# A change to a kernel

A Trainium2 kernel in raw Bass. Each change is traced through the code before it is run; then its result is given, and at the end why.

## The inputs

From the reference program:

~~~python
kernel_name = 'mk_dlrm_tower_d1_rec_r8_28bdd8'
~~~

The reference program's inputs, by name, type and shape:

~~~text
r_dense_t: float32 [512, 256]
ids: int32 [512, 26]
tbl_0: float32 [1250, 64]
tbl_1: float32 [12500, 64]
tbl_2: float32 [12500, 64]
tbl_3: float32 [1250, 64]
tbl_4: float32 [12500, 64]
tbl_5: float32 [1250, 64]
tbl_6: float32 [1250, 64]
tbl_7: float32 [1000, 64]
tbl_8: float32 [1250, 64]
tbl_9: float32 [1250, 64]
tbl_10: float32 [1000, 64]
tbl_11: float32 [1250, 64]
tbl_12: float32 [1250, 64]
tbl_13: float32 [1000, 64]
tbl_14: float32 [1000, 64]
tbl_15: float32 [125000, 64]
tbl_16: float32 [125000, 64]
tbl_17: float32 [1000, 64]
tbl_18: float32 [12500, 64]
tbl_19: float32 [1250, 64]
tbl_20: float32 [1250, 64]
tbl_21: float32 [1000, 64]
tbl_22: float32 [125000, 64]
tbl_23: float32 [12500, 64]
tbl_24: float32 [12500, 64]
tbl_25: float32 [1000, 64]
W_top1: float32 [768, 512]
b_top1: float32 [512]
W_top2: float32 [512, 256]
b_top2: float32 [256]
W_top3: float32 [256, 1]
L0_rec_Wd: float32 [128, 256]
L0_rec_gd: float32 [128]
L0_rec_bd: float32 [128]
L0_rec_Ws: float32 [128, 64]
L0_rec_gs: float32 [128]
L0_rec_bs: float32 [128]
L0_rec_Wsi: float32 [32, 26]
L0_rec_gsi: float32 [32]
L0_rec_bsi: float32 [32]
L0_rec_Wl: float32 [512, 528]
L0_rec_gl: float32 [512]
L0_rec_bl: float32 [512]
~~~

## The kernel

This version passes the check below. Parts that the changes do not touch are left out, as marked.

~~~python
from contextlib import ExitStack
import numpy as np
import concourse.bass as bass
from concourse import mybir
ALU = mybir.AluOpType
ACT = mybir.ActivationFunctionType
AX_X = mybir.AxisListType.X
F32 = mybir.dt.float32
BF16 = mybir.dt.bfloat16
I32 = mybir.dt.int32
P = 128
EPS = 1e-5
B = 512
NF = 26
D = 64
E = 128
PR = 32
DENSE = 256
OUT = 512
KEPT = 384
H1 = 512
H2 = 256
GROUP = 128
NG = B // GROUP
TILES = GROUP * NF // P
PAIRS = TILES // 2
HALF = TILES // 2
QS = 16
QUARTERS = GROUP // QS
ITEMS = PR + 2
SLOTS = QS // 2
NZ = GROUP // 2
KC = PR // 8
ROW_ONE, ROW_S, ROW_XS = 32, 64, 96
ROWS_X = ROW_XS + 1
def span(tile):
    k = tile % HALF
    return P * k // NF, (P * k + P - 1) // NF
SPANS = [span(k)[1] - span(k)[0] + 1 for k in range(HALF)]
AT = [sum(SPANS[:k]) for k in range(HALF)]
NSPAN = sum(SPANS)
def pieces(tile):
    lo, hi = span(tile)
    base = (tile // HALF) * (HALF * P // NF)
    out = []
    for q in range(QUARTERS):
        a, b = max(base + lo, QS * q), min(base + hi, QS * q + QS - 1)
        if a <= b:
            out.append((q, (a - QS * q) * PR, (b - a + 1) * PR, (AT[tile % HALF] + a - base - lo) * PR))
    return out
LAST_PAIR = [((QS * NF * (q + 1) - 1) // P) // 2 for q in range(QUARTERS)]
FIRST_TILE = [QS * NF * q // P for q in range(QUARTERS)]
STEPS = NG * PAIRS
T_AHEAD, U_AHEAD = 4, 2
NORM_LAG, GRAM_LAG, COPY_LAG = 1, 2, 3
def due(step, lag):
    g, j = divmod(step - lag, PAIRS)
    return [(g, q) for q in range(QUARTERS) if LAST_PAIR[q] == j and 0 <= g < NG]
def gram_entry(p, k):
    i, c = p % PR, 4 * k + p // PR
    return None if i == c else (i, c) if i > c else (PR - 1 - i, PR - 1 - c)
NTU, NPY = 3, 3
def wait_if_any(eng, semaphore, value):
    if value > 0:
        eng.wait_ge(semaphore, value)
def dlrm_tower(nc, t):
    ctx = ExitStack()
    with ctx:
        def sb(name, shape, dt=F32):
            return ctx.enter_context(nc.sbuf_tensor(name, shape, dt))
        def pb(name, shape):
            return ctx.enter_context(nc.psum_tensor(name, shape, F32))
        def sem(name):
            return ctx.enter_context(nc.semaphore(name))
        index_parts = sb("index_parts", [P, NG * TILES + HALF], I32)
        ids, bases = index_parts[:, 0:NG * TILES], index_parts[:, NG * TILES:]
        rows_at = sb("rows_at", [P, 2, HALF], I32)
        emb = sb("emb", [P, TILES, D])
        embT = sb("embT", [P, PAIRS, P])
        proj = sb("proj", [P, PAIRS, 2, E])
        junk = sb("junk", [P, 2, E])
# ... lines 82 to 84 left out
        ysq = sb("ysq", [P, 2, QS, PR])
        y_ms = sb("y_ms", [P, QUARTERS, QS])
        y_sd = sb("y_sd", [P, QUARTERS, QS])
        y_r = sb("y_r", [P, QUARTERS, QS])
        T = sb("T", [P, GROUP, ITEMS])
        gram = sb("gram", [2 * PR, 2, ITEMS, NZ])
        zn = sb("zn", [P, KC, 2, NZ])
        zr = sb("zr", [P, KC, 2, NZ])
        zx = sb("zx", [P, 2, NZ])
# ... lines 94 to 131 left out
        wl = sb("wl", [P, KC, OUT])
        wlx = sb("wlx", [PR, OUT])
        wl5 = sb("wl5", [P, OUT])
# ... lines 135 to 151 left out
        TU = [pb(f"tu{i}", [P, 512]) for i in range(NTU)]
        PY = [pb(f"py{i}", [P, QS, PR]) for i in range(NPY)]
        PZ = pb("pz", [P, 512])
        PZv = PZ[:, 0:SLOTS * ITEMS].rearrange("p (b c) -> p b c", c=ITEMS)
        PF = pb("pf", [P, 512])
        l_ids = sem("l_ids")
# ... lines 158 to 160 left out
        l_dense = sem("l_dense")
        l_late = sem("l_late")
        rows_ready = sem("rows_ready")
        gathered = [sem(f"gathered{j}") for j in range(PAIRS)]
        consts_ready = sem("consts_ready")
        t_done = sem("t_done")
        u_done = sem("u_done")
        y_done = sem("y_done")
        z_done = sem("z_done")
        f_done = sem("f_done")
        tz_done = sem("tz_done")
        m1_done = sem("m1_done")
        m2_done = sem("m2_done")
        m3_done = sem("m3_done")
# ... lines 175 to 186 left out
        gram_ready = sem("gram_ready")
        f_sd_ready = sem("f_sd_ready")
        zT_ready = sem("zT_ready")
        h1_ready = sem("h1_ready")
        h2_ready = sem("h2_ready")
        y_ready = sem("y_ready")
# ... lines 193 to 196 left out
        zx_xs_ready = sem("zx_xs_ready")
        wl5_ready = sem("wl5_ready")
# ... lines 199 to 206 left out
        wl_ready = sem("wl_ready")
# ... lines 208 to 217 left out
        stacked = sem("stacked")
        turned = sem("turned")
        merged = sem("merged")
# ... lines 221 to 223 left out
        def _(sp):
            sp.dma_start(index_parts[:, :], t["index_parts"]).then_inc(l_ids, 16)
            sp.dma_start(proj_w[:, :], t["proj_w"]).then_inc(l_proj, 16)
            sp.dma_start(bias9[:, 0:E], t["bs"].partition_broadcast(9)).then_inc(l_nine, 16)
            sp.dma_start(sel9[:, :, :], t["sel9"]).then_inc(l_nine, 16)
            sp.wait_ge(gathered[0], 32)
            for dst, src in ((wl, "wl"), (wlx, "wlx"), (gb, "gb"), (sel, "sel"), (gbsi, "gbsi"), (mask, "mask"),
                             (glbl, "glbl"), (w1, "w1"), (b1, "b1"), (w2, "w2"), (b2, "b2"), (w3, "w3")):
                sp.dma_start(dst[tuple(slice(None) for _ in dst.shape)], t[src]).then_inc(l_late, 16)
            sp.wait_ge(y_ready, NG)
            sp.dma_start(t["out"].rearrange("b one -> one b"), y_row[:, :]).then_inc(stored, 16)
            sp.wait_ge(stored, 16)
        @block.gpsimd
        def _(pool):
            pool.memset(eps[:, :], EPS).then_inc(consts_ready, 1)
            pool.memset(ones[:, :], 1.0).then_inc(consts_ready, 1)
            pool.wait_ge(l_ids, 16)
            def gather_half(g, half):
                if g:
                    pool.wait_ge(t_done, (g - 1) * PAIRS + (HALF + 1) // 2 + half * (HALF // 2))
                pool.tensor_tensor(rows_at[:, half, :], ids[:, g * TILES + half * HALF:g * TILES + (half + 1) * HALF],
                                   bases, ALU.add).then_inc(rows_ready, 1)
                pool.wait_ge(rows_ready, g * 2 + half + 1)
                for k in range(half * HALF, (half + 1) * HALF):
                    pool.indirect_dma_start(
                        emb[:, k, :], None, t["tables"],
                        bass.IndirectOffsetOnAxis(ap=rows_at[:, half, k - half * HALF:k - half * HALF + 1], axis=0),
                    ).then_inc(gathered[k // 2], 16)
            gather_half(0, 0)
            pool.memset(T[:, :, PR + 1:PR + 2], 1.0).then_inc(consts_ready, 1)
            pool.memset(fold[:, :, :], 0.0).then_inc(consts_ready, 1)
            pool.memset(foldx[:, :], 0.0).then_inc(consts_ready, 1)
            pool.memset(zx[:, :, :], 0.0).then_inc(consts_ready, 1)
            pool.wait_ge(consts_ready, 6)
            pool.memset(zx[ROW_ONE:ROW_ONE + 1, :, :], 1.0).then_inc(consts_ready, 1)
            pool.wait_ge(consts_ready, 7)
            gather_half(0, 1)
            for g in range(1, NG):
                gather_half(g, 0)
                gather_half(g, 1)
        @block.tensor
        def _(pe):
            def transposes(g, j):
                pe.wait_ge(gathered[j], g * 32 + 32)
                wait_if_any(pe, proj_ready, g * PAIRS + j + 1 - NTU)
                pe.transpose(TU[(PAIRS * g + j) % NTU][:, 0:P], emb[:, 2 * j:2 * j + 2, :].rearrange("p t d -> p (t d)"),
                             ident).then_inc(t_done, 1)
            def project(g, j):
                pe.wait_ge(embT_ready, g * PAIRS + j + 1)
                pe.matmul(TU[(PAIRS * g + j) % NTU][:, P:P + 2 * E], embT[:, j, :], proj_w[:, P:],
                          start=True, stop=True).then_inc(u_done, 1)
            def combine(g, j):
                pe.wait_ge(proj_ready, g * PAIRS + j + 1)
                for tile in (2 * j, 2 * j + 1):
                    if g == 0 and tile < HALF:
                        pe.wait_ge(wbd_ready, tile + 1)
                    for q, col, n, at in pieces(tile):
                        if tile == FIRST_TILE[q]:
                            wait_if_any(pe, T_ready, g * QUARTERS + q + 1 - NPY)
                            pe.matmul(PY[(QUARTERS * g + q) % NPY][:, :, :].rearrange("p b c -> p (b c)"), bias_l[:, :],
                                      bias_r[:, :, :].rearrange("p b c -> p (b c)"),
                                      start=True, stop=False, skip_group_check=True)
                        mm = pe.matmul(PY[(QUARTERS * g + q) % NPY][:, :, :].rearrange("p b c -> p (b c)")[:, col:col + n],
                                       proj[:, j, tile % 2, :],
                                       wbd[:, :, :].rearrange("p b c -> p (b c)")[:, at:at + n],
                                       start=False, stop=col + n == QS * PR, skip_group_check=True)
                mm.then_inc(y_done, 1)
            def gram_products(g, q):
                pe.wait_ge(T_ready, g * QUARTERS + q + 1)
                if q == 0:
                    pe.wait_ge(xcol_ready, g + 1)
                wait_if_any(pe, gram_ready, g * QUARTERS + q)
                for s in range(QS):
                    h, b = s % 2, s // 2
                    of = T[:, QS * q + s, 0:ITEMS]
                    mm = pe.matmul(PZ[PR * h:PR * h + PR, ITEMS * b:ITEMS * (b + 1)], of[:, 0:PR], of,
                                   start=True, stop=True)
                mm.then_inc(z_done, 1)
            def flat_layer(g):
                pe.wait_ge(merged, g + 1)
                pe.wait_ge(zx_xs_ready, g + 1)
                wait_if_any(pe, y_ready, g)
                for k in range(KC):
                    pe.matmul(PF[:, :], zn[:, k, :, :].rearrange("p h b -> p (h b)"), wl[:, k, :],
                              start=(k == 0), stop=False)
                pe.matmul(PF[:, :], zx[0:ROWS_X, :, :].rearrange("p h b -> p (h b)"), wl5[0:ROWS_X, :],
                          start=False, stop=True).then_inc(f_done, 1)
            def z_transposes(g):
                pe.wait_ge(znorm_ready, g + 1)
                for c in range(KEPT // P):
                    mm = pe.transpose(PF[:, P * c:P * c + P], znorm[:, P * c:P * c + P], ident)
                mm.then_inc(tz_done, 1)
            def mlp1(g):
                pe.wait_ge(zT_ready, g + 1)
                for m in range(H1 // P):
                    for n, c in enumerate((3, 4, 0, 1, 2)):
                        rhs = zT[:, c, :] if c < 3 else denseT[:, c - 3, bass.ds(g * GROUP, GROUP)]
                        mm = pe.matmul(PF[:, P * m:P * m + P], w1[:, c, P * m:P * m + P], rhs,
                                       start=(n == 0), stop=(n == 4))
                mm.then_inc(m1_done, 1)
            def mlp2(g):
                pe.wait_ge(h1_ready, g + 1)
                for m in range(H2 // P):
                    for c in range(H1 // P):
                        mm = pe.matmul(PF[:, P * m:P * m + P], w2[:, c, P * m:P * m + P], h1[:, c, :],
                                       start=(c == 0), stop=(c == H1 // P - 1))
                mm.then_inc(m2_done, 1)
            def mlp3(g):
                pe.wait_ge(h2_ready, g + 1)
                for c in range(H2 // P):
                    mm = pe.matmul(PF[0:1, 0:GROUP], w3[:, c:c + 1], h2[:, c, :],
                                   start=(c == 0), stop=(c == H2 // P - 1))
                mm.then_inc(m3_done, 1)
            def before(g, step):
                if step == 5:
                    flat_layer(g)
                if step == 7:
                    z_transposes(g)
                if step == 8:
                    mlp1(g)
                if step == 10:
                    mlp2(g)
                if step == 11:
                    mlp3(g)
            def bias_sums():
                pe.wait_ge(wsi_ready, 1)
                pe.matmul(PZ[0:9, 0:PR], ones[0:NF, :], wsi_rows[0:NF, 0, :], start=True, stop=True).then_inc(sc_done, 1)
            def x_projected():
                pe.wait_ge(wd_ready, 1)
                pe.wait_ge(l_dense, 32)
                for g in range(NG):
                    for c in range(DENSE // P):
                        mm = pe.matmul(PF[:, E * g:E * g + E], denseT[:, c, GROUP * g:GROUP * (g + 1)], wdT[:, c, :],
                                       start=(c == 0), stop=(c == DENSE // P - 1))
                mm.then_inc(x_done, 1)
            def x_transposes():
                pe.wait_ge(x_rows_ready, 1)
                for g in range(NG):
                    mm = pe.transpose(PF[:, GROUP * g:GROUP * (g + 1)], x_rows[:, g, :], ident)
                mm.then_inc(xt_done, 1)
            def x_sums():
                pe.wait_ge(xT_ready, 1)
                pe.matmul(PF[0:1, :], ones[:, 0:1], xT[:, :], start=True, stop=True).then_inc(xs_done, 1)
            def folded_weights():
                pe.wait_ge(fold_ready, 1)
                pe.wait_ge(xs_ready, 1)
                for k in range(KC):
                    pe.matmul(PF[0:ROWS_X, :], fold[:, k, :], wl[:, k, :], start=(k == 0), stop=False)
                pe.matmul(PF[0:ROWS_X, :], foldx[:, :], wlx[:, :], start=False, stop=True).then_inc(w5_done, 1)
            pe.wait_ge(consts_ready, 2)
            pe.wait_ge(l_proj, 16)
# ... lines 375 to 381 left out
            pe.wait_ge(bias_ready, 1)
            for pair in range(2, T_AHEAD):
                transposes(0, pair)
            for step in range(STEPS + PAIRS):
                g, j = divmod(step, PAIRS)
                if step < STEPS:
                    combine(g, j)
                if step + U_AHEAD < STEPS:
                    project(*divmod(step + U_AHEAD, PAIRS))
                if step + T_AHEAD < STEPS:
                    transposes(*divmod(step + T_AHEAD, PAIRS))
                if step == 0:
                    x_transposes()
                if step == 3:
                    x_sums()
                if step == 8:
                    folded_weights()
                if g:
                    before(g - 1, j)
                for group, quarter in due(step, GRAM_LAG):
                    gram_products(group, quarter)
                if step == PAIRS:
                    pe.wait_ge(wl5_ready, 1)
                    pe.wait_ge(wl_ready, KC)
        @block.scalar
        def _(act):
            act.dma_start(comb_w[:, :], t["comb_w"]).then_inc(l_comb, 16)
            act.dma_start(wdT[:, :, :], t["wdT"]).then_inc(l_dense, 16)
            act.dma_start(denseT[:, :, :], t["denseT"]).then_inc(l_dense, 16)
            def embT_copy(g, j):
                act.wait_ge(t_done, g * PAIRS + j + 1)
                act.activation(embT[:, j, :], TU[(PAIRS * g + j) % NTU][:, 0:P], ACT.Copy).then_inc(embT_ready, 1)
            def u_spread(g, j):
                act.wait_ge(u_done, g * PAIRS + j + 1)
                for i in range(2):
                    a = act.activation(junk[:, i, :], TU[(PAIRS * g + j) % NTU][:, P + E * i:P + E * (i + 1)], ACT.Square,
                                       scale=float(E) ** -0.5, accum_out=u_ms[:, j, i:i + 1])
                a.then_inc(u_ms_ready, 1)
                act.wait_ge(u_ms_ready, g * PAIRS + j + 1)
                act.activation(u_sd[:, j, :], u_ms[:, j, :], ACT.Sqrt, bias=eps[:, :]).then_inc(u_sd_ready, 1)
            def y_square(g, q):
                act.wait_ge(y_done, g * PAIRS + LAST_PAIR[q] + 1)
                act.activation(ysq[:, q % 2, :, :], PY[(QUARTERS * g + q) % NPY][:, :, :], ACT.Square,
                               scale=float(PR) ** -0.5).then_inc(ysq_ready, 1)
            def y_spread(g, q):
                act.wait_ge(y_ms_ready, g * QUARTERS + q + 1)
                act.activation(y_sd[:, q, :], y_ms[:, q, :], ACT.Sqrt, bias=eps[:, :]).then_inc(y_sd_ready, 1)
            def gram_copy(g, q):
                act.wait_ge(z_done, g * QUARTERS + q + 1)
                wait_if_any(act, stacked, 2 * g - 2)
                act.activation(gram[:, g % 2, :, SLOTS * q:SLOTS * (q + 1)], PZv[0:2 * PR].rearrange("p b c -> p c b"),
                               ACT.Copy).then_inc(gram_ready, 1)
            def x_columns(g):
                wait_if_any(act, z_done, g * QUARTERS)
                act.activation(T[:, :, PR], xT[:, bass.ds(g * GROUP, GROUP)], ACT.Copy).then_inc(xcol_ready, 1)
            def before(g, step):
                if step == 3:
                    wait_if_any(act, f_done, g)
                    act.activation(zx[ROW_XS:ROW_XS + 1, :, :].rearrange("p h b -> p (h b)"),
                                   xs[ROW_XS:ROW_XS + 1, g, :, :].rearrange("p h b -> p (h b)"),
                                   ACT.Copy).then_inc(zx_xs_ready, 1)
                if step == 6:
                    act.wait_ge(f_mv_ready, g + 1)
                    act.activation(f_sd[:, :], f_mv[:, 1:2], ACT.Sqrt, bias=eps[:, :]).then_inc(f_sd_ready, 1)
                if step == 7:
                    act.wait_ge(tz_done, g + 1)
                    for c in range(KEPT // P):
                        a = act.activation(zT[:, c, :].rearrange("p (b h) -> p h b", h=2),
                                           PF[:, P * c:P * c + P].rearrange("p (h b) -> p h b", h=2),
                                           ACT.Identity, scale=glbl[:, 0, c:c + 1], bias=glbl[:, 1, c:c + 1])
                    a.then_inc(zT_ready, 1)
                if step == 9:
                    act.wait_ge(m1_done, g + 1)
                    for m in range(H1 // P):
                        a = act.activation(h1[:, m, :], PF[:, P * m:P * m + P], ACT.Relu, bias=b1[:, m:m + 1])
                    a.then_inc(h1_ready, 1)
                if step == 10:
                    act.wait_ge(m2_done, g + 1)
                    for m in range(H2 // P):
                        a = act.activation(h2[:, m, :], PF[:, P * m:P * m + P], ACT.Relu, bias=b2[:, m:m + 1])
                    a.then_inc(h2_ready, 1)
                if step == 12:
                    act.wait_ge(m3_done, g + 1)
                    act.activation(y_row[0:1, bass.ds(g * GROUP, GROUP)], PF[0:1, 0:GROUP],
                                   ACT.Copy).then_inc(y_ready, 1)
            def x_spread():
                act.wait_ge(x_done, 1)
                for g in range(NG):
                    a = act.activation(xsq[:, g, :], PF[:, E * g:E * g + E], ACT.Square, scale=float(E) ** -0.5,
                                       accum_out=x_ms[:, g:g + 1])
                a.then_inc(x_ms_ready, 1)
                act.wait_ge(x_ms_ready, 1)
                act.activation(x_sd[:, :], x_ms[:, :], ACT.Sqrt, bias=eps[:, :]).then_inc(x_sd_ready, 1)
            def x_scaled():
                act.wait_ge(xt_done, 1)
                act.activation(xT[:, :], PF[:, :], ACT.Identity, scale=gdbd[:, 0:1],
                               bias=gdbd[:, 1:2]).then_inc(xT_ready, 1)
            act.wait_ge(consts_ready, 2)
# ... lines 480 to 485 left out
            u_spread(0, 1)
            for pair in range(2, T_AHEAD):
                embT_copy(0, pair)
            for step in range(STEPS + PAIRS):
                g, j = divmod(step, PAIRS)
                if step == PAIRS:
                    act.wait_ge(l_late, 16 * 12)
                    act.wait_ge(consts_ready, 7)
                for group, quarter in due(step, COPY_LAG):
                    gram_copy(group, quarter)
                for group, quarter in due(step, 0):
                    y_square(group, quarter)
                if step + U_AHEAD < STEPS:
                    u_spread(*divmod(step + U_AHEAD, PAIRS))
                if step + T_AHEAD < STEPS:
                    embT_copy(*divmod(step + T_AHEAD, PAIRS))
                for group, quarter in due(step, 0):
                    y_spread(group, quarter)
                if step == 1:
                    x_scaled()
                if j == 2 and g < NG:
                    x_columns(g)
                if step == 4:
                    act.wait_ge(xs_done, 1)
                    act.activation(xs[ROW_XS:ROW_XS + 1, :, :, :].rearrange("p g h b -> p g b h"),
                                   PF[0:1, :].rearrange("p (g b h) -> p g b h", g=NG, h=2),
                                   ACT.Copy).then_inc(xs_ready, 1)
                if step == 10:
                    act.wait_ge(w5_done, 1)
                    act.activation(wl5[0:ROWS_X, :], PF[0:ROWS_X, :], ACT.Copy).then_inc(wl5_ready, 1)
                if g:
                    before(g - 1, j)
        @block.vector
        def _(dve):
            steps = [0]
            def chain(ins):
                steps[0] += 1
                ins.then_inc(dve_setup, 1)
                dve.wait_ge(dve_setup, steps[0])
            def centre(w, m, n):
                chain(dve.tensor_reduce(m, w, AX_X, ALU.add))
                chain(dve.tensor_scalar(m, m, -1.0 / n, None, ALU.mult))
                bc = m.unsqueeze(2).to_broadcast([*w.shape]) if len(w.shape) == 3 else m.to_broadcast([*w.shape])
                return dve.tensor_tensor(w, w, bc, ALU.add)
            def bias_parts():
                dve.wait_ge(l_nine, 32)
# ... lines 532 to 540 left out
                chain(dve.tensor_copy(bias_l[:, :], acc9[:, 0:E]))
                dve.tensor_copy(bias_r[:, :, :], acc9[:, E:].unsqueeze(1).to_broadcast([9, QS, PR])).then_inc(bias_ready, 1)
            def place(k):
                n = SPANS[k]
                dve.tensor_tensor(wbd[:, AT[k]:AT[k] + n, :], wsi_rows[:, k, :].unsqueeze(1).to_broadcast([P, n, PR]),
                                  in_span[:, AT[k]:AT[k] + n].unsqueeze(2).to_broadcast([P, n, PR]),
                                  ALU.mult).then_inc(wbd_ready, 1)
            def x_normalised():
                dve.wait_ge(x_sd_ready, 1)
                dve.reciprocal(x_r[:, :], x_sd[:, :]).then_inc(x_r_ready, 1)
                dve.wait_ge(x_r_ready, 1)
                dve.tensor_tensor(x_rows[:, :, :], PF[:, :].rearrange("p (g e) -> p g e", e=E),
                                  x_r[:, :].unsqueeze(2).to_broadcast([P, NG, E]), ALU.mult).then_inc(x_rows_ready, 1)
            def fold_weights():
                dve.wait_ge(l_late, 16 * 12)
                dve.wait_ge(consts_ready, 7)
                ga, gB, ba, bB = (gb[:, i, :] for i in range(4))
                chain(dve.tensor_tensor(gg[:, 0, :], ga, gB, ALU.mult))
                chain(dve.tensor_tensor(gg[:, 1, :], ga, bB, ALU.mult))
                chain(dve.tensor_tensor(gg[:, 2, :], gB, ba, ALU.mult))
                chain(dve.tensor_tensor(gg[:, 3, :], ba, bB, ALU.mult))
                chain(dve.tensor_tensor(fold_b[:, :, :], sel[:, 1, :, :],
                                        gg[:, 2, :].unsqueeze(2).to_broadcast([P, KC, PR]), ALU.mult))
                to = fold[:, :, ROW_S:ROW_S + PR]
                chain(dve.tensor_tensor(to, sel[:, 0, :, :], gg[:, 1, :].unsqueeze(2).to_broadcast([P, KC, PR]), ALU.mult))
                chain(dve.tensor_tensor(to, to, fold_b[:, :, :], ALU.add))
                chain(dve.tensor_scalar(fold[:, :, ROW_ONE:ROW_ONE + 1], gg[:, 3, :].unsqueeze(2), float(E), None,
                                        ALU.mult))
                chain(dve.tensor_scalar(foldx[:, 0:PR], ident[0:PR, 0:PR], gbsi[:, 0:1], None, ALU.mult))
                dve.tensor_copy(foldx[:, ROW_XS:ROW_XS + 1], gbsi[:, 1:2]).then_inc(fold_ready, 1)
            def scale_wl(k):
                dve.wait_ge(w5_done, 1)
                dve.tensor_scalar(wl[:, k, :], wl[:, k, :], gg[:, 0, k:k + 1], None, ALU.mult).then_inc(wl_ready, 1)
            def project(g, j):
                dve.wait_ge(u_sd_ready, g * PAIRS + j + 1)
                dve.reciprocal(u_r[:, j, :], u_sd[:, j, :]).then_inc(u_r_ready, 1)
                dve.wait_ge(u_r_ready, g * PAIRS + j + 1)
                for i in range(2):
                    a = dve.scalar_tensor_tensor(out=proj[:, j, i, :], in0=TU[(PAIRS * g + j) % NTU][:, P + E * i:P + E * (i + 1)],
                                                 scalar=u_r[:, j, i:i + 1], in1=gs_b,
                                                 op0=ALU.mult, op1=ALU.mult)
                a.then_inc(proj_ready, 1)
            def y_sums(g, q):
                dve.wait_ge(ysq_ready, g * QUARTERS + q + 1)
                dve.tensor_reduce(y_ms[:, q, :], ysq[:, q % 2, :, :], AX_X, ALU.add).then_inc(y_ms_ready, 1)
            def normalise(g, q):
                dve.wait_ge(y_sd_ready, g * QUARTERS + q + 1)
                dve.reciprocal(y_r[:, q, :], y_sd[:, q, :]).then_inc(y_r_ready, 1)
                dve.wait_ge(y_r_ready, g * QUARTERS + q + 1)
                dve.tensor_tensor(T[:, QS * q:QS * (q + 1), 0:PR], PY[(QUARTERS * g + q) % NPY][:, :, :],
                                  y_r[:, q, :].unsqueeze(2).to_broadcast([P, QS, PR]), ALU.mult).then_inc(T_ready, 1)
            def stack(g, h):
                dve.wait_ge(gram_ready, g * QUARTERS + QUARTERS)
                wait_if_any(dve, f_done, g)
                of = gram[PR * h:PR * h + PR, g % 2, :, :]
                for r in range(4):
                    dve.tensor_copy(zn[PR * r:PR * r + PR, :, h, :], of[:, r:PR // 2:4, :])
                    dve.tensor_copy(zr[PR * r:PR * r + PR, :, h, :], of[:, PR - 1 - r:PR // 2 - 1:-4, :])
                dve.tensor_copy(zx[0:PR, h, :], of[:, PR, :])
                dve.tensor_copy(zx[ROW_S:ROW_S + PR, h, :], of[:, PR + 1, :]).then_inc(stacked, 1)
            def merge(g):
                dve.wait_ge(stacked, 2 * g + 2)
                flat = zr[:, :, :, :].rearrange("p k h b -> p (k h b)")
                dve.stream_shuffle(flat, flat, [PR - 1 - i for i in range(PR)]).then_inc(turned, 1)
                dve.wait_ge(turned, g + 1)
                dve.copy_predicated(zn[:, :, :, :].rearrange("p k h b -> p k (h b)"),
                                    mask[:, :].unsqueeze(2).to_broadcast([P, KC, GROUP]),
                                    zr[:, :, :, :].rearrange("p k h b -> p k (h b)")).then_inc(merged, 1)
            def before(g, step):
                if step == 3:
                    stack(g, 0)
                if step == 4:
                    stack(g, 1)
                    merge(g)
                if step == 6:
                    dve.wait_ge(f_done, g + 1)
                    dve.bn_stats(f_bn[:, :], PF[:, :]).then_inc(f_bn_ready, 1)
                    dve.wait_ge(f_bn_ready, g + 1)
                    dve.bn_aggr(f_mv[:, :], f_bn[:, :]).then_inc(f_mv_ready, 1)
                if step == 7:
                    dve.wait_ge(f_sd_ready, g + 1)
                    dve.reciprocal(f_r[:, :], f_sd[:, :]).then_inc(f_r_ready, 1)
                    dve.wait_ge(f_r_ready, g + 1)
                    dve.tensor_scalar(znorm[:, :], PF[:, 0:KEPT], f_mv[:, 0:1], f_r[:, :],
                                      ALU.subtract, ALU.mult).then_inc(znorm_ready, 1)
            dve.wait_ge(l_proj, 16)
# ... lines 627 to 637 left out
            place(3)
            project(0, 1)
            x_normalised()
            for step in range(STEPS + PAIRS):
                g, j = divmod(step, PAIRS)
                for tile in (2 * step + 4, 2 * step + 5):
                    if tile < HALF:
                        place(tile)
                for group, quarter in due(step, NORM_LAG):
                    normalise(group, quarter)
                if g and j == 7:
                    before(g - 1, j)
                for group, quarter in due(step, 0):
                    y_sums(group, quarter)
                if step + U_AHEAD < STEPS:
                    project(*divmod(step + U_AHEAD, PAIRS))
                if step == 6:
                    fold_weights()
                if 10 <= step < 10 + KC:
                    scale_wl(step - 10)
                if g and j != 7:
                    before(g - 1, j)
def layouts(inputs):
    f32 = np.float32
    a = {k: np.asarray(v) for k, v in inputs.items()}
    tables = [a[f"tbl_{f}"] for f in range(NF)]
    base = np.cumsum([0] + [x.shape[0] for x in tables[:-1]]).astype(np.int32)
    row = np.arange(HALF * P)
    out = {"tables": np.concatenate(tables, axis=0)}
    ids = a["ids"].reshape(NG * TILES, P).T
    out["index_parts"] = np.concatenate([ids, base[row % NF].reshape(HALF, P).T], axis=1)
    wsT = np.zeros((2, D, 2, E), f32)
    wsT[0, :, 0] = wsT[1, :, 1] = a["L0_rec_Ws"].T
    out["proj_w"] = np.concatenate([np.eye(P, dtype=f32), wsT.reshape(P, 2 * E)], axis=1)
    in_span = np.zeros((P, NSPAN), f32)
    for k in range(HALF):
        for p in range(P):
            in_span[p, AT[k] + (P * k + p) // NF - span(k)[0]] = 1
    wsi_rows = a["L0_rec_Wsi"].T[(row % NF).reshape(HALF, P).T]
    out["comb_w"] = np.concatenate([wsi_rows.reshape(P, HALF * PR), in_span, np.tile(a["L0_rec_gs"], (P, 1)),
                                    a["L0_rec_gd"][:, None], a["L0_rec_bd"][:, None]], axis=1)
    out["bs"] = a["L0_rec_bs"]
    nine = np.arange(9)[:, None]
    sel9 = np.zeros((9, 3, E + PR), f32)
    sel9[:, :, :E] = (nine // 3 == np.arange(3))[:, :, None]
    sel9[:, :, E:] = (nine % 3 == np.arange(3))[:, :, None]
    out["sel9"] = sel9
    out["wdT"] = np.ascontiguousarray(a["L0_rec_Wd"].T.reshape(DENSE // P, P, E).transpose(1, 0, 2))
    out["denseT"] = np.ascontiguousarray(a["r_dense_t"].T.reshape(DENSE // P, P, B).transpose(1, 0, 2))
    wl_in, gsi, bsi = a["L0_rec_Wl"], a["L0_rec_gsi"], a["L0_rec_bsi"]
    wl = np.zeros((P, KC, OUT), f32)
    gb = np.zeros((P, 4, KC), f32)
    sel = np.zeros((P, 2, KC, PR), f32)
    mask = np.zeros((P, KC), np.int32)
    for p in range(P):
        for k in range(KC):
            if gram_entry(p, k):
                i, c = gram_entry(p, k)
                wl[p, k, :] = wl_in[:, (i + 1) * i // 2 + c + 1]
                gb[p, :, k] = gsi[c], gsi[i], bsi[c], bsi[i]
                sel[p, 0, k, c] = sel[p, 1, k, i] = 1
                mask[p, k] = p % PR < 4 * k + p // PR
    out |= {"wl": wl, "gb": gb, "sel": sel, "mask": mask}
    out["wlx"] = np.stack([wl_in[:, (i + 1) * i // 2] for i in range(PR)], axis=0)
    out["gbsi"] = np.stack([gsi, bsi], axis=1)
    glbl = np.stack([a["L0_rec_gl"][:KEPT], a["L0_rec_bl"][:KEPT]])
    out["glbl"] = np.ascontiguousarray(glbl.reshape(2, KEPT // P, P).transpose(2, 0, 1))
    w1 = np.concatenate([a["W_top1"][:KEPT], a["W_top1"][OUT:]], axis=0)
    out["w1"] = np.ascontiguousarray(w1.reshape(-1, P, H1).transpose(1, 0, 2))
    out["b1"] = np.ascontiguousarray(a["b_top1"].reshape(-1, P).T)
    out["w2"] = np.ascontiguousarray(a["W_top2"].reshape(-1, P, H2).transpose(1, 0, 2))
    out["b2"] = np.ascontiguousarray(a["b_top2"].reshape(-1, P).T)
    out["w3"] = np.ascontiguousarray(a["W_top3"].reshape(-1, P).T)
    return out
def kernel(**inputs):
    import concourse.bacc as bacc
    from concourse.bass_utils import run_bass_kernel_spmd
    nc = bacc.Bacc("TRN2", target_bir_lowering=False, num_devices=1)
    arrays = {f"{k}_dram": v for k, v in layouts(inputs).items()}
    t = {k[:-5]: nc.dram_tensor(k, v.shape, mybir.dt.from_np(v.dtype), kind="ExternalInput").ap()
         for k, v in arrays.items()}
    t["out"] = nc.dram_tensor("y_dram", (B, 1), F32, kind="ExternalOutput").ap()
    dlrm_tower(nc, t)
    r = run_bass_kernel_spmd(nc, [arrays], core_ids=[0])
    return r.results[0]["y_dram"]
~~~

## The check

Each version is built for the chip and then run in the instruction-level simulator with its race detector on. The run must end, and the outputs must be finite and agree with the reference within bounds. A version can fail by a data race, a semaphore race, a deadlock, NaN or inf, wrong values, a read of memory that it has not written, or a refusal by the build. The simulator fills memory that was never written with NaN and refuses most reads of bytes that still belong to an earlier tile. The race detector takes semaphore waits and drains, with what follows from them, as order. Queue order serves between TensorE's matmuls and transposes, except in the row-tile case below; on another engine it does not order a compute instruction's write after an earlier compute instruction's read, whatever the distance. It also counts as data races, when nothing orders them, two engines on one PSUM bank and 32-partition quadrant, reads included; two matmuls from different row tiles of one tiling mode into one bank and quadrant; and two Pool instructions in which different Q7 cores both read or both write the same 16 partitions, the cores being counted from each operand's start partition. A wait on an engine's compute instruction covers its earlier compute instructions. Most reads of SBUF or PSUM bytes last written under another tensor's name are refused, padding included.

## Change 1, to the kernel above

~~~diff
--- before.py
+++ after.py
@@ -59,6 +59,7 @@
 def gram_entry(p, k):
     i, c = p % PR, 4 * k + p // PR
     return None if i == c else (i, c) if i > c else (PR - 1 - i, PR - 1 - c)
+PARTS = [(h, r) for h in range(2) for r in range(4)]
 NTU, NPY = 3, 3
 def wait_if_any(eng, semaphore, value):
     if value > 0:
@@ -74,8 +75,8 @@
             return ctx.enter_context(nc.semaphore(name))
         index_parts = sb("index_parts", [P, NG * TILES + HALF], I32)
         ids, bases = index_parts[:, 0:NG * TILES], index_parts[:, NG * TILES:]
-        rows_at = sb("rows_at", [P, 2, HALF], I32)
-        emb = sb("emb", [P, TILES, D])
+        rows_at = sb("rows_at", [P, NG * TILES // HALF, HALF], I32)
+        emb = sb("emb", [P, NG * TILES, D])
         embT = sb("embT", [P, PAIRS, P])
         proj = sb("proj", [P, PAIRS, 2, E])
         junk = sb("junk", [P, 2, E])
@@ -161,7 +162,7 @@
         l_dense = sem("l_dense")
         l_late = sem("l_late")
         rows_ready = sem("rows_ready")
-        gathered = [sem(f"gathered{j}") for j in range(PAIRS)]
+        gathered = [sem(f"gathered{pair}") for pair in range(STEPS)]
         consts_ready = sem("consts_ready")
         t_done = sem("t_done")
         u_done = sem("u_done")
@@ -238,18 +239,17 @@
             pool.memset(eps[:, :], EPS).then_inc(consts_ready, 1)
             pool.memset(ones[:, :], 1.0).then_inc(consts_ready, 1)
             pool.wait_ge(l_ids, 16)
-            def gather_half(g, half):
-                if g:
-                    pool.wait_ge(t_done, (g - 1) * PAIRS + (HALF + 1) // 2 + half * (HALF // 2))
-                pool.tensor_tensor(rows_at[:, half, :], ids[:, g * TILES + half * HALF:g * TILES + (half + 1) * HALF],
-                                   bases, ALU.add).then_inc(rows_ready, 1)
-                pool.wait_ge(rows_ready, g * 2 + half + 1)
-                for k in range(half * HALF, (half + 1) * HALF):
+            def gather(tiles):
+                for k in tiles:
                     pool.indirect_dma_start(
                         emb[:, k, :], None, t["tables"],
-                        bass.IndirectOffsetOnAxis(ap=rows_at[:, half, k - half * HALF:k - half * HALF + 1], axis=0),
+                        bass.IndirectOffsetOnAxis(ap=rows_at[:, k // HALF, k % HALF:k % HALF + 1], axis=0),
                     ).then_inc(gathered[k // 2], 16)
-            gather_half(0, 0)
+            pool.tensor_tensor(rows_at[:, :, :], ids.rearrange("p (h k) -> p h k", k=HALF),
+                               bases.unsqueeze(1).to_broadcast([P, NG * TILES // HALF, HALF]),
+                               ALU.add).then_inc(rows_ready, 1)
+            pool.wait_ge(rows_ready, 1)
+            gather(range(HALF))
             pool.memset(T[:, :, PR + 1:PR + 2], 1.0).then_inc(consts_ready, 1)
             pool.memset(fold[:, :, :], 0.0).then_inc(consts_ready, 1)
             pool.memset(foldx[:, :], 0.0).then_inc(consts_ready, 1)
@@ -257,16 +257,13 @@
             pool.wait_ge(consts_ready, 6)
             pool.memset(zx[ROW_ONE:ROW_ONE + 1, :, :], 1.0).then_inc(consts_ready, 1)
             pool.wait_ge(consts_ready, 7)
-            gather_half(0, 1)
-            for g in range(1, NG):
-                gather_half(g, 0)
-                gather_half(g, 1)
+            gather(range(HALF, NG * TILES))
         @block.tensor
         def _(pe):
             def transposes(g, j):
-                pe.wait_ge(gathered[j], g * 32 + 32)
+                pe.wait_ge(gathered[g * PAIRS + j], 32)
                 wait_if_any(pe, proj_ready, g * PAIRS + j + 1 - NTU)
-                pe.transpose(TU[(PAIRS * g + j) % NTU][:, 0:P], emb[:, 2 * j:2 * j + 2, :].rearrange("p t d -> p (t d)"),
+                pe.transpose(TU[(PAIRS * g + j) % NTU][:, 0:P], emb[:, g * TILES + 2 * j:g * TILES + 2 * j + 2, :].rearrange("p t d -> p (t d)"),
                              ident).then_inc(t_done, 1)
             def project(g, j):
                 pe.wait_ge(embT_ready, g * PAIRS + j + 1)
@@ -299,30 +296,36 @@
                     mm = pe.matmul(PZ[PR * h:PR * h + PR, ITEMS * b:ITEMS * (b + 1)], of[:, 0:PR], of,
                                    start=True, stop=True)
                 mm.then_inc(z_done, 1)
-            def flat_layer(g):
-                pe.wait_ge(merged, g + 1)
-                pe.wait_ge(zx_xs_ready, g + 1)
-                wait_if_any(pe, y_ready, g)
-                for k in range(KC):
-                    pe.matmul(PF[:, :], zn[:, k, :, :].rearrange("p h b -> p (h b)"), wl[:, k, :],
-                              start=(k == 0), stop=False)
-                pe.matmul(PF[:, :], zx[0:ROWS_X, :, :].rearrange("p h b -> p (h b)"), wl5[0:ROWS_X, :],
-                          start=False, stop=True).then_inc(f_done, 1)
+            def flat_layer(g, chunks):
+                for k in chunks:
+                    if k == 0:
+                        pe.wait_ge(merged, g + 1)
+                        pe.wait_ge(zx_xs_ready, g + 1)
+                        wait_if_any(pe, y_ready, g)
+                        if g == 0:
+                            pe.wait_ge(wl5_ready, 1)
+                            pe.wait_ge(wl_ready, KC)
+                    if k < KC:
+                        mm = pe.matmul(PF[:, :], zn[:, k, :, :].rearrange("p h b -> p (h b)"), wl[:, k, :],
+                                       start=(k == 0), stop=False)
+                    else:
+                        pe.matmul(PF[:, :], zx[0:ROWS_X, :, :].rearrange("p h b -> p (h b)"), wl5[0:ROWS_X, :],
+                                  start=False, stop=True).then_inc(f_done, 1)
             def z_transposes(g):
                 pe.wait_ge(znorm_ready, g + 1)
                 for c in range(KEPT // P):
                     mm = pe.transpose(PF[:, P * c:P * c + P], znorm[:, P * c:P * c + P], ident)
                 mm.then_inc(tz_done, 1)
-            def mlp1(g):
+            def mlp1(g, columns):
                 pe.wait_ge(zT_ready, g + 1)
-                for m in range(H1 // P):
+                for m in columns:
                     for n, c in enumerate((3, 4, 0, 1, 2)):
                         rhs = zT[:, c, :] if c < 3 else denseT[:, c - 3, bass.ds(g * GROUP, GROUP)]
                         mm = pe.matmul(PF[:, P * m:P * m + P], w1[:, c, P * m:P * m + P], rhs,
                                        start=(n == 0), stop=(n == 4))
                 mm.then_inc(m1_done, 1)
             def mlp2(g):
-                pe.wait_ge(h1_ready, g + 1)
+                pe.wait_ge(h1_ready, 2 * g + 2)
                 for m in range(H2 // P):
                     for c in range(H1 // P):
                         mm = pe.matmul(PF[:, P * m:P * m + P], w2[:, c, P * m:P * m + P], h1[:, c, :],
@@ -334,16 +337,22 @@
                     mm = pe.matmul(PF[0:1, 0:GROUP], w3[:, c:c + 1], h2[:, c, :],
                                    start=(c == 0), stop=(c == H2 // P - 1))
                 mm.then_inc(m3_done, 1)
-            def before(g, step):
-                if step == 5:
-                    flat_layer(g)
-                if step == 7:
+            def last_layers(g, since):
+                if since == 8:
+                    flat_layer(g, (0, 1))
+                if since == 9:
+                    flat_layer(g, (2, 3))
+                if since == 10:
+                    flat_layer(g, (4,))
+                if since == 12:
                     z_transposes(g)
-                if step == 8:
-                    mlp1(g)
-                if step == 10:
+                if since == 14:
+                    mlp1(g, (0, 1))
+                if since == 15:
+                    mlp1(g, (2, 3))
+                if since == 17:
                     mlp2(g)
-                if step == 11:
+                if since == 19:
                     mlp3(g)
             def bias_sums():
                 pe.wait_ge(wsi_ready, 1)
@@ -382,7 +391,7 @@
             pe.wait_ge(bias_ready, 1)
             for pair in range(2, T_AHEAD):
                 transposes(0, pair)
-            for step in range(STEPS + PAIRS):
+            for step in range(STEPS + 2 * PAIRS):
                 g, j = divmod(step, PAIRS)
                 if step < STEPS:
                     combine(g, j)
@@ -396,13 +405,10 @@
                     x_sums()
                 if step == 8:
                     folded_weights()
-                if g:
-                    before(g - 1, j)
                 for group, quarter in due(step, GRAM_LAG):
                     gram_products(group, quarter)
-                if step == PAIRS:
-                    pe.wait_ge(wl5_ready, 1)
-                    pe.wait_ge(wl_ready, KC)
+                for group in range(NG):
+                    last_layers(group, step - PAIRS * (group + 1))
         @block.scalar
         def _(act):
             act.dma_start(comb_w[:, :], t["comb_w"]).then_inc(l_comb, 16)
@@ -428,39 +434,39 @@
                 act.activation(y_sd[:, q, :], y_ms[:, q, :], ACT.Sqrt, bias=eps[:, :]).then_inc(y_sd_ready, 1)
             def gram_copy(g, q):
                 act.wait_ge(z_done, g * QUARTERS + q + 1)
-                wait_if_any(act, stacked, 2 * g - 2)
+                wait_if_any(act, stacked, g - 1)
                 act.activation(gram[:, g % 2, :, SLOTS * q:SLOTS * (q + 1)], PZv[0:2 * PR].rearrange("p b c -> p c b"),
                                ACT.Copy).then_inc(gram_ready, 1)
             def x_columns(g):
                 wait_if_any(act, z_done, g * QUARTERS)
                 act.activation(T[:, :, PR], xT[:, bass.ds(g * GROUP, GROUP)], ACT.Copy).then_inc(xcol_ready, 1)
-            def before(g, step):
-                if step == 3:
+            def last_layers(g, since):
+                if since == 3:
                     wait_if_any(act, f_done, g)
                     act.activation(zx[ROW_XS:ROW_XS + 1, :, :].rearrange("p h b -> p (h b)"),
                                    xs[ROW_XS:ROW_XS + 1, g, :, :].rearrange("p h b -> p (h b)"),
                                    ACT.Copy).then_inc(zx_xs_ready, 1)
-                if step == 6:
+                if since == 11:
                     act.wait_ge(f_mv_ready, g + 1)
                     act.activation(f_sd[:, :], f_mv[:, 1:2], ACT.Sqrt, bias=eps[:, :]).then_inc(f_sd_ready, 1)
-                if step == 7:
+                if since == 12:
                     act.wait_ge(tz_done, g + 1)
                     for c in range(KEPT // P):
                         a = act.activation(zT[:, c, :].rearrange("p (b h) -> p h b", h=2),
                                            PF[:, P * c:P * c + P].rearrange("p (h b) -> p h b", h=2),
                                            ACT.Identity, scale=glbl[:, 0, c:c + 1], bias=glbl[:, 1, c:c + 1])
                     a.then_inc(zT_ready, 1)
-                if step == 9:
-                    act.wait_ge(m1_done, g + 1)
-                    for m in range(H1 // P):
+                if since in (15, 16):
+                    act.wait_ge(m1_done, 2 * g + since - 14)
+                    for m in range(2 * (since - 15), 2 * (since - 14)):
                         a = act.activation(h1[:, m, :], PF[:, P * m:P * m + P], ACT.Relu, bias=b1[:, m:m + 1])
                     a.then_inc(h1_ready, 1)
-                if step == 10:
+                if since == 18:
                     act.wait_ge(m2_done, g + 1)
                     for m in range(H2 // P):
                         a = act.activation(h2[:, m, :], PF[:, P * m:P * m + P], ACT.Relu, bias=b2[:, m:m + 1])
                     a.then_inc(h2_ready, 1)
-                if step == 12:
+                if since == 20:
                     act.wait_ge(m3_done, g + 1)
                     act.activation(y_row[0:1, bass.ds(g * GROUP, GROUP)], PF[0:1, 0:GROUP],
                                    ACT.Copy).then_inc(y_ready, 1)
@@ -486,7 +492,7 @@
             u_spread(0, 1)
             for pair in range(2, T_AHEAD):
                 embT_copy(0, pair)
-            for step in range(STEPS + PAIRS):
+            for step in range(STEPS + 2 * PAIRS):
                 g, j = divmod(step, PAIRS)
                 if step == PAIRS:
                     act.wait_ge(l_late, 16 * 12)
@@ -503,7 +509,7 @@
                     y_spread(group, quarter)
                 if step == 1:
                     x_scaled()
-                if j == 2 and g < NG:
+                if j == 2 and step < STEPS:
                     x_columns(g)
                 if step == 4:
                     act.wait_ge(xs_done, 1)
@@ -513,8 +519,8 @@
                 if step == 10:
                     act.wait_ge(w5_done, 1)
                     act.activation(wl5[0:ROWS_X, :], PF[0:ROWS_X, :], ACT.Copy).then_inc(wl5_ready, 1)
-                if g:
-                    before(g - 1, j)
+                for group in range(NG):
+                    last_layers(group, step - PAIRS * (group + 1))
         @block.vector
         def _(dve):
             steps = [0]
@@ -589,35 +595,42 @@
                 dve.wait_ge(y_r_ready, g * QUARTERS + q + 1)
                 dve.tensor_tensor(T[:, QS * q:QS * (q + 1), 0:PR], PY[(QUARTERS * g + q) % NPY][:, :, :],
                                   y_r[:, q, :].unsqueeze(2).to_broadcast([P, QS, PR]), ALU.mult).then_inc(T_ready, 1)
-            def stack(g, h):
-                dve.wait_ge(gram_ready, g * QUARTERS + QUARTERS)
+            def stack(g, samples, parts, signal):
+                dve.wait_ge(gram_ready, g * QUARTERS + (samples.stop + SLOTS - 1) // SLOTS)
                 wait_if_any(dve, f_done, g)
-                of = gram[PR * h:PR * h + PR, g % 2, :, :]
-                for r in range(4):
-                    dve.tensor_copy(zn[PR * r:PR * r + PR, :, h, :], of[:, r:PR // 2:4, :])
-                    dve.tensor_copy(zr[PR * r:PR * r + PR, :, h, :], of[:, PR - 1 - r:PR // 2 - 1:-4, :])
-                dve.tensor_copy(zx[0:PR, h, :], of[:, PR, :])
-                dve.tensor_copy(zx[ROW_S:ROW_S + PR, h, :], of[:, PR + 1, :]).then_inc(stacked, 1)
+                for h, r in parts:
+                    of = gram[PR * h:PR * h + PR, g % 2, :, samples]
+                    dve.tensor_copy(zn[PR * r:PR * r + PR, :, h, samples], of[:, r:PR // 2:4, :])
+                    a = dve.tensor_copy(zr[PR * r:PR * r + PR, :, h, samples], of[:, PR - 1 - r:PR // 2 - 1:-4, :])
+                    if r == 3:
+                        dve.tensor_copy(zx[0:PR, h, samples], of[:, PR, :])
+                        a = dve.tensor_copy(zx[ROW_S:ROW_S + PR, h, samples], of[:, PR + 1, :])
+                if signal:
+                    a.then_inc(stacked, 1)
             def merge(g):
-                dve.wait_ge(stacked, 2 * g + 2)
+                dve.wait_ge(stacked, g + 1)
                 flat = zr[:, :, :, :].rearrange("p k h b -> p (k h b)")
                 dve.stream_shuffle(flat, flat, [PR - 1 - i for i in range(PR)]).then_inc(turned, 1)
                 dve.wait_ge(turned, g + 1)
                 dve.copy_predicated(zn[:, :, :, :].rearrange("p k h b -> p k (h b)"),
                                     mask[:, :].unsqueeze(2).to_broadcast([P, KC, GROUP]),
                                     zr[:, :, :, :].rearrange("p k h b -> p k (h b)")).then_inc(merged, 1)
-            def before(g, step):
-                if step == 3:
-                    stack(g, 0)
-                if step == 4:
-                    stack(g, 1)
+            def last_layers(g, since):
+                if g < NG - 1 and 3 <= since < 7:
+                    stack(g, slice(0, NZ), PARTS[2 * (since - 3):2 * (since - 2)], since == 6)
+                if g == NG - 1:
+                    if since in (0, 1):
+                        stack(g, slice(0, NZ - 2 * SLOTS), PARTS[4 * since:4 * since + 4], False)
+                    if since == 3:
+                        stack(g, slice(NZ - 2 * SLOTS, NZ), PARTS, True)
+                if since == 7:
                     merge(g)
-                if step == 6:
+                if since == 11:
                     dve.wait_ge(f_done, g + 1)
                     dve.bn_stats(f_bn[:, :], PF[:, :]).then_inc(f_bn_ready, 1)
                     dve.wait_ge(f_bn_ready, g + 1)
                     dve.bn_aggr(f_mv[:, :], f_bn[:, :]).then_inc(f_mv_ready, 1)
-                if step == 7:
+                if since == 12:
                     dve.wait_ge(f_sd_ready, g + 1)
                     dve.reciprocal(f_r[:, :], f_sd[:, :]).then_inc(f_r_ready, 1)
                     dve.wait_ge(f_r_ready, g + 1)
@@ -638,15 +651,16 @@
             place(3)
             project(0, 1)
             x_normalised()
-            for step in range(STEPS + PAIRS):
+            for step in range(STEPS + 2 * PAIRS):
                 g, j = divmod(step, PAIRS)
                 for tile in (2 * step + 4, 2 * step + 5):
                     if tile < HALF:
                         place(tile)
                 for group, quarter in due(step, NORM_LAG):
                     normalise(group, quarter)
-                if g and j == 7:
-                    before(g - 1, j)
+                for group in range(NG):
+                    if step - PAIRS * (group + 1) == 12:
+                        last_layers(group, 12)
                 for group, quarter in due(step, 0):
                     y_sums(group, quarter)
                 if step + U_AHEAD < STEPS:
@@ -655,8 +669,9 @@
                     fold_weights()
                 if 10 <= step < 10 + KC:
                     scale_wl(step - 10)
-                if g and j != 7:
-                    before(g - 1, j)
+                for group in range(NG):
+                    if step - PAIRS * (group + 1) != 12:
+                        last_layers(group, step - PAIRS * (group + 1))
 def layouts(inputs):
     f32 = np.float32
     a = {k: np.asarray(v) for k, v in inputs.items()}
~~~

### Trace

**Step 1. Inventory.**
- `PARTS` is new: eight (h, r) pairs.
- `rows_at` becomes [128, 8, 13] and `emb` becomes [128, 104, 64]. `gathered` grows from 13 to 52 semaphores.
- Pool: one add over all indices, then `gather(tiles)`. The waits on `t_done` are gone.
- PE `transposes`: new semaphore and `emb` index.
- PE `flat_layer(g, chunks)`: bank PF in three pieces. The `wl5_ready` and `wl_ready` waits move inside it.
- PE `mlp1(g, columns)`: two halves of PF, `m1_done` twice per group. `mlp2` waits `h1_ready` 2g+2.
- `before` becomes `last_layers(g, since)` on three engines, with 78 loop steps.
- Scalar: `gram_copy` waits `stacked` g-1, and h1 is written in two halves from PF.
- Vector: `stack` takes samples and parts, and `stacked` counts one per group.

**Step 2. Constants.** TILES = 26, PAIRS = 13, HALF = 13, NG = 4, STEPS = 52, QUARTERS = 8, NZ = 64, SLOTS = 8. `LAST_PAIR` = 1, 3, 4, 6, 8, 9, 11, 12.

**Step 3. Gathers.** Does each transpose meet its own tiles? k = 0 gives `rows_at[:, 0, 0]` and `gathered[0]`. k = 12 and 13 both raise `gathered[6]`, at rows (0, 12) and (1, 0). k = 103 gives row (7, 12) and `gathered[51]`. PE at (3, 12) waits `gathered[51]` for 32 and reads tiles 102 and 103. Both DMAs must deliver all 16 increments to reach 32, so no partial count passes. The add takes int32 [128, 8, 13] operands, `bases` broadcast over eight halves, and Pool waits `rows_ready` 1 before using the offsets. The removed `t_done` waits protected reuse of `emb` and `rows_at`; each place is now written once. Closed.

**Step 4. Space.** `emb` grows by 19,968 B and `rows_at` by 312 B per partition. Some declarations are left out, so no exact total can be formed. The large visible items (`emb` 26,624, T 17,408, `gram` 17,408, `proj` 13,312, `wl` 8,192) leave wide room under about 208 KiB. The 39 added semaphores sit within the 256 on the core, of which some are reserved.

**Step 5. Gram buffer reuse.** `gram_copy(g, q)` overwrites half g % 2, last read by `stack(g - 2)`. `stacked` reaches g-1 when groups 0..g-2 are stacked. For g = 2 it waits for 1, raised at since 6 of group 0 (step 19), before the copy at step 30. Closed by `wait_if_any(act, stacked, g - 1)`.

**Step 6. Stack pieces.** For groups 0 to 2, since 3..6 takes `PARTS[0:2]`, `[2:4]`, `[4:6]`, `[6:8]`, all after `gram_ready` 8g+8. The last part is (1, 3), so the signalled copy is the final zx copy. For group 3, samples 0..47 wait for 24 + 55 // 8 = 30 and samples 48..63 for 32. Quarter 5 is copied at step 39 + 9 + 3 = 51 and quarter 7 at 54, ahead of since 0 (52) and since 3 (55). Quarters 6 and 7 go to samples 48..63, disjoint from what since 0 and 1 read. Each copy has one SBUF input, and every start partition is a multiple of 32.

Could a new write to `zn` or `zr` meet a read from the previous group? `wait_if_any(dve, f_done, g)` stands behind `flat_layer(g - 1)`, which itself waited for `merged`. That covers the PE reads and the `copy_predicated` read. `merge` then waits `stacked` g+1.

**Step 7. Flat layer in three pieces.** Group 0 runs at steps 21, 22 and 23. Does another PE write to PF fall between them? `folded_weights` is at step 8, and intervening matmuls go to TU, PY and PZ. k = 0 has `start`, the zx product has `stop`, so the sum is kept. For the next group, `mlp3(g)` is at since 19, which is since 6 of g+1, and its copy is at since 7. `flat_layer(g + 1)` at since 8 waits `y_ready` g+1. Weights are covered by the two waits inside `g == 0`. Closed.

**Step 8. Norm and transposes.** `bn_stats` waits `f_done`; `znorm` is made at since 12; `z_transposes` waits `znorm_ready`; the Scalar read waits `tz_done`. Vector runs since 12 early in its step, after Scalar's `f_sd` of the step before. No cycle appears. The last event is group 3's since 20, step 72, inside 78.

**Step 9. The h1 exchange.** PF is one 2 KiB bank over 128 partitions. For group 0:
- PE, step 27: `mlp1(0, (0, 1))` writes PF columns 0..255; `m1_done` becomes 1.
- PE, step 28: `mlp1(0, (2, 3))` writes PF columns 256..511. Its only own wait is `pe.wait_ge(zT_ready, g + 1)`, met since step 25.
- Scalar, step 28: `act.wait_ge(m1_done, 2 * g + since - 14)` waits for 1, then reads PF columns 0..255 in two activations.

Columns are disjoint, but is the bank free? The Trainium skill's PSUM page says TensorE writing and ScalarE reading one bank and quadrant at once raise a collision even at disjoint columns; bank and quadrant must be guarded, not addresses.

**Step 10. Could another wait order the pair?** The Scalar read must finish before the second half starts, or start after it. The first needs PE to wait on a Scalar instruction at or after the h1 activations. Those activations are last in Scalar's step 28. PE's waits before its second half are `proj_ready` for pair 28, `embT_ready` for pair 30 (issued by Scalar in step 26), `proj_ready` for transposing pair 32 (value 30), and gram waits for quarters already due. `proj_ready` 30 rests on `u_sd_ready` 30, issued in step 27. None rests on `h1_ready`. The second needs Scalar to wait `m1_done` 2 or a later increment of PE's matmuls or transposes; it waits `m1_done` 2 only at since 16, and for nothing later of PE's before these reads. `mlp2` waits `h1_ready` 2g+2, but that is after the second `mlp1` half. The pair is open in every group: steps 28, 41, 54 and 67.

**Step 11. The other half.** At since 16 Scalar waits `m1_done` 2g+2 and reads columns 256..511; PE's next PF write is `mlp2`, after `h1_ready` 2g+2. That half is ordered, so values would come out right were there no collision.

**Step 12. Weighing.** Gathers, stacking, the split flat layer and the loop lengths close. The fault is PE's `mlp1(g, (2, 3))` writing bank PF while Scalar's first h1 activations read it, with no semaphore path either way. It follows from the program's waits rather than from timing, so the race detector should report it at group 0. No earlier build fault or deadlock was found. The forecast is a data race on a PSUM bank.

Verdict before the run: it fails with a data race (chance of passing: 4 in 100).

### Result

The version failed with a data race.

~~~text
PsumBankConflict: PSUM bank conflict (core 0): Activation READ(pf) and the earlier PE WRITE(pf) both use PSUM bank 7, partitions 0-31, and nothing orders them: the earlier instruction is PE instruction #456 and engine Activation is only synchronized with PE instructions through #446.
Prior Instruction I-1057 :  PE Matmult out=[dt.float32@pf_set+384:[[512, 128], [1, 128]]] in=[dt.float32@zT_set+256:[[384, 128], [1, 128]], dt.float32@w1_set+1408:[[2560, 128], [1, 128]]] start_tensor_calc=False stop_tensor_calc=True tile_size=(128, 128) tile_position=(0, 0)  update:S[m1_done]++1
Current Instruction I-2062 : ACT Activation wait:S[m1_done]>=1 out=[dt.float32@h1_set:[[512, 128], [1, 128]]] in=[dt.float32@pf_set:[[512, 128], [1, 128]], dt.float32@b1_set:[[4, 128], [1, 1]], 1, 0] func=ActivationFunctionType.Relu 
~~~

## Trying a fix

Steps 9 and 10 found this fault. PE #456 writes pf+384 as the last of ten matmuls in `mlp1(g, (2, 3))`. The Activation's `m1_done` wait for 1 reaches only #446, the end of the first half, while it reads pf columns from 0.

~~~diff
--- before.py
+++ after.py
@@ -350,4 +350,5 @@
                     mlp1(g, (0, 1))
                 if since == 15:
+                    pe.wait_ge(h1_ready, 2 * g + 1)
                     mlp1(g, (2, 3))
                 if since == 17:
~~~

`h1_ready` 2g+1 comes from the second activation reading the first half, so PE starts the second half with PF free. Scalar reaches it using only PE work placed earlier in that step, so no cycle appears. The next `h1_ready` increment follows `m1_done` 2g+2 and hence this wait. Later PF users keep their waits. The remaining risk is a fault hidden elsewhere, such as the interleaved `gram` pieces or a left-out line. Chance of passing: 90 in 100.

The patched version passed the check.

The text before the patch misnames #446. The first half ends in step 27, and `combine`, `project` and `transposes` of step 28 come before the second half. By count, the ten matmuls are #447 to #456, so #446 is the transpose of pair 32, which Scalar has met through its `t_done` wait in `embT_copy`; the `m1_done` wait for 1 reaches an earlier instruction still. The second half stays uncovered either way.

The run confirms that `h1_ready` 2g+1 before the second half orders the pair in the simulator; the patched version was not run on a chip. The patch cures the fault and keeps both splits. It gives up the overlap of PE's second half with Scalar's first h1 reads. Another place to mend is Scalar's first h1 wait, raised to `m1_done` 2g+2.

## Why change 1 failed

The rule comes from the check and from the Trainium skill's PSUM page: two engines on one PSUM bank and quadrant must be ordered, whichever columns they touch. In the passing kernel one `m1_done` covered all four columns, and `mlp2` waited for `h1_ready` before rewriting PF. On a chip, accesses that overlap in time raise `PSUM_COLLISION` and the reader mostly gets wrong data, by the skill page; not run there.

The trace in hindsight. Steps 9 and 10 decided it, and the run showed that pair in group 0. Recounted, the steps 28, 41, 54 and 67 hold.

Step 10's list is loose. It leaves out the `gathered[32]` wait of the transpose in step 28, which rests on Pool's gathers and the index load before them, not on Scalar. The gram waits it names do not occur in step 28, since no quarter is due there. Neither changes the finding.

The pass of the patched version supports, in the simulator, the closings on gathers, stacking and the split flat layer. The space estimate in step 4 rested partly on left-out declarations; the build of the patched version settles it.

To carry over. When matmuls that fill one PSUM bank are split and signalled in pieces, check whether a reader released by the first piece can overlap the writes of the next piece in the same bank and quadrant, even at disjoint columns.
